# A change to a kernel

A Trainium2 kernel in raw Bass. Each change is traced through the code before it is run; then its result is given, and at the end why.

## The inputs

The reference program's inputs, by name, type and shape:

~~~text
x: float32 [8, 128, 512]
itok_B_0_23: int32 [8]
L0_cond_W: float32 [512, 512]
L0_cond_b: float32 [512]
L0_cond_lora_As: float32 [32, 512, 16]
L0_cond_lora_Bs: float32 [32, 16, 512]
L0_ffn_base_w: float32 [512, 512]
L0_ffn_base_b: float32 [512]
L0_ffn_A: float32 [64, 512]
L0_ffn_B: float32 [16, 512, 64]
L0_ffn_router_w: float32 [16, 512]
~~~

## The kernel

This version passes the check below. Parts that the changes do not touch are left out, as marked.

~~~python
from contextlib import ExitStack
import concourse.bass as bass
from concourse import mybir
F32 = mybir.dt.float32
F32R = mybir.dt.float32r
I32 = mybir.dt.int32
ALU = mybir.AluOpType
ACT = mybir.ActivationFunctionType
AX_X = mybir.AxisListType.X
P = 128
NT = 8
D = 512
KC = D // P
R = 16
RH = 64
E = 16
SMALL = RH + E
W2N = D + SMALL
MVN = R + W2N
MVA = MVN + R
W2H = W2N // 2
MVH = MVN // 2
BANK = 512
GN = E * RH
GC = GN // P
GH = GC // 2
SLOTS = 32
AL = 2 * KC * R
LORA_SCALE = 2.0
DELTA_SCALE = 0.5
TOPW_EPS = 1e-6
HR = 4 * R
HT = HR + 2
NB = 3
FOLDS = (1, 0, 2, 3)
W_LEFT, W_RIGHT = slice(0, D // 2), slice(D // 2, D)
W2_LEFT, W2_RIGHT = slice(D, D + W2H), slice(D + W2H, D + W2N)
WARM_UP = 11
ACT_TABLES = 2
def adaln_ffn_kernel(nc, x_t, x_n, w_cat, tables, slots, b1, b2, experts, out):
    with ExitStack() as ctx:
        def sb(name, shape, dt=F32):
            return ctx.enter_context(nc.sbuf_tensor(name, shape, dt))
        def bank(name, shape=(P, D)):
            return ctx.enter_context(nc.psum_tensor(name, list(shape), F32))
        def sem(name):
            return ctx.enter_context(nc.semaphore(name))
# ... lines 48 to 50 left out
        w_raw = w_raw_all[:, :].rearrange("p (k n) -> p k n", k=KC)
        lora_raw = sb("lora_raw", [P, NT, AL])
        exp_raw_all = sb("exp_raw_all", [P, GC * D])
        exp_raw = exp_raw_all[:, :].rearrange("p (c n) -> p c n", c=GC)
        slot_row = sb("slot_row", [1, NT], I32)
        b1_col = sb("b1_col", [P, KC])
        b2_row = sb("b2_row", [1, D])
        w_hi_all = sb("w_hi_all", [P, KC * (D + W2N)], F32R)
        w_lo_all = sb("w_lo_all", [P, KC * (D + W2N)], F32R)
        w_hi = w_hi_all[:, :].rearrange("p (k n) -> p k n", k=KC)
# ... lines 61 to 65 left out
        c_hi = sb("c_hi", [P, W2N], F32R)
        c_lo = sb("c_lo", [P, W2N], F32R)
        bias_part = sb("bias_part", [P, W2N])
        bp_hi = sb("bp_hi", [P, W2N], F32R)
        bp_lo = sb("bp_lo", [P, W2N], F32R)
        bias_hi = sb("bias_hi", [HT, W2N], F32R)
        low_row = sb("low_row", [HT, 1])
        c_stack = sb("c_stack", [HT, NT, W2N], F32R)
        e_hi = sb("e_hi", [P, GC, D], F32R)
        e_lo = sb("e_lo", [P, GC, D], F32R)
        x_hi = sb("x_hi", [P, 2, KC, P], F32R)
        x_lo = sb("x_lo", [P, 2, KC, P], F32R)
        ident = sb("ident", [P, P])
        ones = sb("ones", [P, P], F32R)
        zeros = e_hi[:, 0, 0:2 * P]
        h_stack = sb("h_stack", [P, HT])
        ht = sb("ht", [HT, 2, P], F32R)
        h_first = sb("h_first", [P, P])
        ht_first_hi = sb("ht_first_hi", [P, P], F32R)
        ht_first_lo = sb("ht_first_lo", [P, P], F32R)
        routed = sb("routed", [P, 2, SMALL])
        neg_max = sb("neg_max", [P, 1])
        probs = sb("probs", [P, E + 8])
# ... lines 89 to 100 left out
        spill = nc.dram_tensor("spill", (NT, 2, GC, P), F32, kind="Internal").ap()
        pairs = [bank(f"pair{n}", (P, 2 * BANK)) for n in range(4)]
        ps_c = pairs[1]
        ps_b = pairs[2]
        ps_z = pairs[0:2]
        ps_d = [pairs[2][:, 0:BANK], pairs[2][:, BANK:]]
        ps_warm = pairs[3][:, BANK:BANK + 2 * P]
        ps_ht = pairs[3][0:HT, 0:P]
        ps_ht_first = pairs[3][:, 0:P]
        ps_rt = pairs[3][0:SMALL, P:2 * P]
        rest = pairs[3][:, BANK:BANK + E + 8]
        picked = pairs[3][:, BANK + 2 * E:BANK + 3 * E]
        ps_last = [ps_d[1][:, 0:D // 2], pairs[0][:, 0:D // 2]]
        def w2_cols(ps):
            return ps[:, BANK - W2H:BANK + W2H]
        a_cols = (slice(0, R), slice(MVN, MVA))
        z_lora = (BANK - MVH, BANK + MVH - R)
        z_small = (BANK - MVH + R, BANK - MVH)
# ... lines 119 to 128 left out
        in_b = sem("in_b")
# ... lines 130 to 133 left out
        stacked_bias = sem("stacked_bias")
# ... lines 135 to 149 left out
        ch_done = sem("ch_done")
        cl_done = sem("cl_done")
        bias_step = sem("bias_step")
# ... lines 153 to 155 left out
        bh_done = sem("bh_done")
        bias_rows = sem("bias_rows")
        eh_done = sem("eh_done")
        el_pool_done = sem("el_pool_done")
        el_done = sem("el_done")
        warm = sem("warm")
        pe_warm = sem("pe_warm")
        consts = sem("consts")
        low_row_set = sem("low_row_set")
        xh_done = sem("xh_done")
        lah_done = sem("lah_done")
        xl_early = sem("xl_early")
# ... lines 168 to 170 left out
        hh_done = sem("hh_done")
        hl_done = sem("hl_done")
        pe_ht = sem("pe_ht")
        ht_done = sem("ht_done")
        ht_first_done = sem("ht_first_done")
        pe_z = sem("pe_z")
        small_done = sem("small_done")
        max_done = sem("max_done")
# ... lines 179 to 198 left out
        def _(sp):
            def load_w(k):
                sp.dma_start(w_raw[:, k, :], w_cat[k]).then_inc(in_w[k], 16)
            for n, cols in enumerate((W2_LEFT, W2_RIGHT)):
                sp.dma_start(w_raw[:, 0, cols], w_cat[0, :, cols]).then_inc(in_w2_side[n], 16)
            for k in range(1, KC):
                load_w(k)
            sp.dma_start(b1_col[:, :], b1).then_inc(in_b, 16)
            sp.dma_start(b2_row[:, :], b2).then_inc(in_b, 16)
            sp.dma_start(xt_raw[:, 0:2, :], x_t[:, 0:2, :]).then_inc(in_xt[0], 16)
            sp.wait_ge(in_slots, 16)
            for t in range(NT - ACT_TABLES):
                slot = sp.value_load(slot_row[0:1, t:t + 1], min_val=0, max_val=SLOTS - 1)
                src = tables[bass.ds(slot, 1), :, :].rearrange("o p n -> p (o n)")
                sp.dma_start(lora_raw[:, t, :], src).then_inc(in_lora, 16)
            def load_experts(q):
                js = slice(q * GC // 4, (q + 1) * GC // 4)
                sp.dma_start(exp_raw[:, js, :], experts[:, js, :]).then_inc(in_exp[q], 16)
            def load_residual(q):
                ts = slice(2 * q, 2 * q + 2)
                sp.dma_start(xn[:, ts, :], x_n[:, ts, :]).then_inc(in_xn[q], 16)
# ... lines 220 to 227 left out
            def stack_rows(t):
                for part, done, row in ((c_hi, ch_done, 0), (c_lo, cl_done, 2 * R)):
                    sp.wait_ge(done, 1)
                    sp.dma_start(c_stack[row:row + 2 * R, t, :].bitcast(F32),
                                 part[R * t:R * t + R, :].unsqueeze(1).to_broadcast([R, 2, W2N]).bitcast(F32)
                                 ).then_inc(stacked[t], 16)
            for t in range(1, 3):
                stack_rows(t)
            sp.wait_ge(bias_rows, 1)
            sp.dma_start(c_stack[HR:HT, 2:NT, :].bitcast(F32),
                         c_stack[HR:HT, 1:2, :].to_broadcast([2, NT - 2, W2N]).bitcast(F32)
                         ).then_inc(stacked_bias, 16)
            for t in range(3, 5):
                stack_rows(t)
            def spread_routing(t):
                b = t % NB
                sp.wait_ge(wc_done, t + 1)
                sp.dma_start(spill[t].rearrange("a j n -> (a j) n"), weight_cols[:, b, :]).then_inc(spilled[b], 16)
                sp.wait_ge(rt_done, t + 1)
                sp.dma_start(hidden[RH:P, b, :], hidden[0:RH, b, :]).then_inc(doubled[b], 16)
                sp.wait_ge(spilled[b], 16 * (t // NB + 1))
                if t >= NB:
                    sp.wait_ge(g_done, 2 * (t - NB) + 2)
                for a in range(2):
                    sp.dma_start(weight_rows[a * RH:(a + 1) * RH, b, :, :],
                                 spill[t, a].partition_broadcast(RH)).then_inc(spread[b], 16)
            def store(t):
                sp.wait_ge(out_done, t + 1)
                sp.dma_start(out[t], xn[:, t, :]).then_inc(stored, 16)
# ... lines 257 to 276 left out
        def _(pool):
            pool.dma_start(slot_row[:, :], slots).then_inc(in_slots, 16)
            pool.memset(ident[:, :], 0.0).then_inc(consts, 1)
            pool.wait_ge(consts, 1)
            pool.affine_select(out=ident[:, :], in_=ident[:, :], compare_op=ALU.not_equal, fill=1.0,
                               base=0, pattern=[[-1, P]], channel_multiplier=1).then_inc(consts, 1)
            pool.memset(ones[:, :].bitcast(F32), 1.0).then_inc(consts, 1)
            pool.memset(probs[:, E:E + 8], -1.0).then_inc(consts, 1)
            pool.memset(h_stack[:, HR:HT], 1.0).then_inc(consts, 1)
            pool.memset(h_first[:, :], 0.0).then_inc(consts, 1)
            def x_lo_part(t):
                par = t % 2
                pool.wait_ge(xh_done, t + 1)
                pool.tensor_tensor(x_lo[:, par].rearrange("p k n -> p (k n)"), xt_raw[:, t, :],
                                   x_hi[:, par].rearrange("p k n -> p (k n)").bitcast(F32),
                                   ALU.subtract).then_inc(x_done, 1)
            def lora_a_parts(t):
                cols = a_cols[t % 2]
                la = lora_raw[:, t, 0:KC * R].rearrange("p (k r) -> p k r", k=KC)
                pool.wait_ge(in_lora, 16 * NT)
                if t >= 2:
                    pool.wait_ge(pe_first, t - 1)
                pool.tensor_copy(p_hi[:, :, cols], la).then_inc(lah_done, 1)
                pool.wait_ge(lah_done, t + 1)
                pool.tensor_tensor(p_lo[:, :, cols], la, p_hi[:, :, cols].bitcast(F32),
                                   ALU.subtract).then_inc(x_done, 1)
            def split_experts_lo(q):
                js = slice(q * GC // 4, (q + 1) * GC // 4)
                pool.wait_ge(eh_done, q + 1)
                pool.tensor_tensor(e_lo[:, js, :], exp_raw[:, js, :], e_hi[:, js, :].bitcast(F32),
                                   ALU.subtract).then_inc(el_pool_done, 1)
            pool.wait_ge(ph_done, 1)
            lora_a_parts(0)
            lora_a_parts(1)
            x_lo_part(2)
            lora_a_parts(2)
            split_experts_lo(2)
            x_lo_part(3)
            lora_a_parts(3)
            split_experts_lo(3)
            for t in range(4, NT):
                x_lo_part(t)
                lora_a_parts(t)
        @block.scalar
        def _(act):
            for n, cols in enumerate((W_LEFT, W_RIGHT)):
                act.dma_start(w_raw[:, 0, cols], w_cat[0, :, cols]).then_inc(in_w_side[n], 16)
            act.wait_ge(in_w_side[0], 16)
            nc.scalar.activation(w_hi[:, 0, W_LEFT], w_raw[:, 0, W_LEFT], ACT.Copy).then_inc(wh_left, 1)
            act.wait_ge(in_w_side[1], 16)
            nc.scalar.activation(w_hi[:, 0, W_RIGHT], w_raw[:, 0, W_RIGHT], ACT.Copy).then_inc(wh_done, 1)
            act.wait_ge(in_slots, 16)
            for t in range(NT - ACT_TABLES, NT):
# ... lines 330 to 335 left out
            def x_hi_part(t):
                par = t % 2
                if t >= 2:
                    act.wait_ge(pe_x, t - 1)
                nc.scalar.activation(x_hi[:, par].rearrange("p k n -> p (k n)"), xt_raw[:, t, :],
                                     ACT.Copy).then_inc(xh_done, 1)
            def split_experts(q):
                js = slice(q * GC // 4, (q + 1) * GC // 4)
                act.wait_ge(in_exp[q], 16)
                nc.scalar.activation(e_hi[:, js, :], exp_raw[:, js, :], ACT.Copy).then_inc(eh_done, 1)
            def folded_hi(n):
                act.wait_ge(pe_p, n + 1)
                nc.scalar.activation(p_hi[:, FOLDS[n], R:MVN], w2_cols(pairs[FOLDS[n]]),
                                     ACT.Copy).then_inc(ph_done, 1)
# ... lines 350 to 353 left out
            nc.scalar.activation(lb_hi[:, :, :].rearrange("p k (t r) -> p t k r", t=NT),
                                 lora_raw[:, :, KC * R:AL].rearrange("p t (k r) -> p t k r", k=KC),
                                 ACT.Copy).then_inc(lbh_done, 1)
            for n in range(KC):
                folded_hi(n)
            act.wait_ge(pe_warm, 1)
            split_experts(0)
            split_experts(1)
            act.wait_ge(bias_step, KC + 1)
            nc.scalar.activation(bp_hi[:, :], bias_part[:, :], ACT.Copy).then_inc(bph_done, 1)
            act.wait_ge(pe_c, 1)
            nc.scalar.activation(c_hi[:, :], w2_cols(ps_c), ACT.Copy).then_inc(ch_done, 1)
            def lora_first():
                z = z_lora[0]
                act.wait_ge(pe_first, 1)
                act.wait_ge(consts, 6)
                nc.scalar.activation(h_first[:, 0:R], ps_z[0][:, z:z + R], ACT.Copy,
                                     scale=LORA_SCALE).then_inc(hh_done, 1)
            def lora_first_t():
                act.wait_ge(pe_ht, 1)
                nc.scalar.activation(ht_first_hi[:, :], ps_ht_first, ACT.Copy).then_inc(ht_done, 1)
            h_parts = h_stack[:, 0:HR].rearrange("p (a r b) -> p a b r", a=2, b=2)
            def lora_hi(t):
                z = z_lora[t % 2]
                act.wait_ge(pe_first, t + 1)
                if t >= 2:
                    act.wait_ge(pe_ht, t)
                src = ps_z[t % 2][:, z:z + R].unsqueeze(1).to_broadcast([P, 2, R])
                nc.scalar.activation(h_parts[:, :, 0, :].bitcast(F32R), src, ACT.Copy, scale=LORA_SCALE).then_inc(hh_done, 1)
            def lora_t(t):
                act.wait_ge(pe_ht, t + 1)
                if t >= 3:
                    act.wait_ge(pe_z, t - 1)
                nc.scalar.activation(ht[:, t % 2, :], ps_ht, ACT.Copy).then_inc(ht_done, 1)
            def exps(t):
                act.wait_ge(small_done, t + 1)
                act.wait_ge(max_done, t + 1)
                if t >= 1:
                    act.wait_ge(picked_done, t)
                    act.wait_ge(den0_done, t)
                else:
                    act.wait_ge(consts, 6)
                nc.scalar.activation(probs[:, 0:E], routed[:, t % 2, RH:SMALL], ACT.Exp,
                                     bias=neg_max[:, 0:1],
                                     accum_out=prob_sum[:, 0:1]).then_inc(exp_done, 1)
            def routing_rows(t):
                b = t % NB
                act.wait_ge(pe_rt, t + 1)
                if t >= NB:
                    act.wait_ge(spilled[b], 16 * (t // NB))
                    act.wait_ge(g_done, 2 * (t - NB) + 2)
                nc.scalar.activation(weight_cols[:, b, :], ps_rt[RH:SMALL, :], ACT.Copy).then_inc(wc_done, 1)
                nc.scalar.activation(hidden[0:RH, b, :], ps_rt[0:RH, :], ACT.Copy).then_inc(rt_done, 1)
            def g_hi(t, half):
                js = slice(half * GH, (half + 1) * GH)
                act.wait_ge(g_done, 2 * t + half + 1)
                if t >= 2:
                    act.wait_ge(pe_d, t - 1)
                nc.scalar.activation(gt_hi[:, t % 2, js, :], g[:, js, :], ACT.Copy).then_inc(gh_done, 1)
            lora_first()
            split_experts(2)
            lora_first_t()
            act.wait_ge(pe_bias, 1)
            nc.scalar.activation(bias_hi[HR:HT, :], w2_cols(ps_b)[HR:HT, :], ACT.Copy).then_inc(bh_done, 1)
            act.wait_ge(in_xt[1], 16)
            x_hi_part(2)
            lora_hi(1)
            exps(0)
            lora_t(1)
            x_hi_part(3)
            split_experts(3)
            lora_hi(2)
# ... lines 426 to 452 left out
        @block.vector
        def _(dve):
            nc.vector.memset(zeros.bitcast(F32), 0.0).then_inc(warm, 1)
            nc.vector.memset(low_row[HR:HT, :], -1.0).then_inc(low_row_set, 1)
            dve.wait_ge(low_row_set, 1)
            nc.vector.memset(low_row[HR:HR + 1, :], 0.0).then_inc(low_row_set, 1)
            def first_block_hi(n, cols):
                dve.wait_ge(in_w2_side[n], 16)
                nc.vector.tensor_copy(w_hi[:, 0, cols], w_raw[:, 0, cols]).then_inc(wh_first, 1)
            def first_block_lo(cols, done):
                nc.vector.tensor_tensor(w_lo[:, 0, cols], w_raw[:, 0, cols], w_hi[:, 0, cols].bitcast(F32),
                                        ALU.subtract).then_inc(done, 1)
            first_block_hi(0, W2_LEFT)
            dve.wait_ge(wh_first, 1)
# ... lines 467 to 474 left out
            for k in range(1, KC):
# ... lines 476 to 481 left out
                nc.vector.tensor_tensor(w_lo[:, k, 0:D], w_raw[:, k, 0:D], w_hi[:, k, 0:D].bitcast(F32),
                                        ALU.subtract).then_inc(wl_done, 1)
            def x_lo_early(t):
                dve.wait_ge(xh_done, t + 1)
                nc.vector.tensor_tensor(x_lo[:, t].rearrange("p k n -> p (k n)"), xt_raw[:, t, :],
                                        x_hi[:, t].rearrange("p k n -> p (k n)").bitcast(F32),
                                        ALU.subtract).then_inc(xl_early, 1)
            def bias_part_of(k):
                if k == 0:
                    dve.wait_ge(in_b, 32)
                    nc.vector.tensor_scalar(bias_part[:, :], w_raw[:, 0, D:], b1_col[:, 0:1], None,
                                            ALU.mult).then_inc(bias_step, 1)
                    dve.wait_ge(bias_step, 1)
                    nc.vector.tensor_tensor(bias_part[0:1, SMALL:], bias_part[0:1, SMALL:], b2_row[0:1, :],
                                            ALU.add).then_inc(bias_step, 1)
                else:
                    dve.wait_ge(bias_step, k + 1)
                    nc.vector.scalar_tensor_tensor(out=bias_part[:, :], in0=w_raw[:, k, D:],
                                                   scalar=b1_col[:, k:k + 1], in1=bias_part[:, :],
                                                   op0=ALU.mult, op1=ALU.add).then_inc(bias_step, 1)
            def folded_lo(n):
                dve.wait_ge(ph_done, n + 1)
                m = FOLDS[n]
                nc.vector.tensor_tensor(p_lo[:, m, R:MVN], w2_cols(pairs[m]),
                                        p_hi[:, m, R:MVN].bitcast(F32), ALU.subtract).then_inc(pl_done, 1)
            def split_experts_lo(q):
                js = slice(q * GC // 4, (q + 1) * GC // 4)
                dve.wait_ge(eh_done, q + 1)
                nc.vector.tensor_tensor(e_lo[:, js, :], exp_raw[:, js, :], e_hi[:, js, :].bitcast(F32),
                                        ALU.subtract).then_inc(el_done, 1)
            x_lo_early(0)
            x_lo_early(1)
# ... lines 514 to 527 left out
            nc.vector.tensor_tensor(bp_lo[:, :], bias_part[:, :], bp_hi[:, :].bitcast(F32),
                                    ALU.subtract).then_inc(bpl_done, 1)
            dve.wait_ge(ch_done, 1)
            nc.vector.tensor_tensor(c_lo[:, :], w2_cols(ps_c), c_hi[:, :].bitcast(F32),
                                    ALU.subtract).then_inc(cl_done, 1)
            def lora_first_lo():
                dve.wait_ge(ht_done, 1)
                nc.vector.tensor_tensor(ht_first_lo[:, :], ps_ht_first, ht_first_hi[:, :].bitcast(F32),
                                        ALU.subtract).then_inc(ht_first_done, 1)
            def stack_bias():
                dve.wait_ge(bh_done, 1)
                dve.wait_ge(low_row_set, 2)
                nc.vector.scalar_tensor_tensor(out=c_stack[HR:HT, 1, :], in0=bias_hi[HR:HT, :].bitcast(F32),
                                               scalar=low_row[HR:HT, 0:1], in1=w2_cols(ps_b)[HR:HT, :],
                                               op0=ALU.mult, op1=ALU.add).then_inc(bias_rows, 1)
            h_parts = h_stack[:, 0:HR].rearrange("p (a r b) -> p a b r", a=2, b=2)
            def lora_lo(t):
                z = z_lora[t % 2]
                dve.wait_ge(hh_done, t + 1)
                nc.vector.scalar_tensor_tensor(
                    out=h_parts[:, :, 1, :].bitcast(F32R),
                    in0=ps_z[t % 2][:, z:z + R].unsqueeze(1).to_broadcast([P, 2, R]),
                    scalar=LORA_SCALE, in1=h_parts[:, :, 0, :],
                    op0=ALU.mult, op1=ALU.subtract).then_inc(hl_done, 1)
            def read_z(t):
                par = t % 2
                dve.wait_ge(pe_z, t + 1)
                if t >= 2:
                    dve.wait_ge(pe_rt, t - 1)
                if t >= 1:
                    dve.wait_ge(exp_done, t)
                nc.vector.tensor_copy(routed[:, par, :],
                                      ps_z[par][:, z_small[par]:z_base[par]]).then_inc(small_done, 1)
                dve.wait_ge(small_done, t + 1)
                nc.vector.tensor_reduce(neg_max[:, :], routed[:, par, RH:SMALL], AX_X, ALU.max,
                                        negate=True).then_inc(max_done, 1)
                dve.wait_ge(in_xn[t // 2], 16)
                nc.vector.tensor_tensor(xn[:, t, :], ps_z[par][:, z_base[par]:z_base[par] + D], xn[:, t, :],
                                        ALU.add).then_inc(acc_done, 1)
            def route(t):
                dve.wait_ge(consts, 6)
                dve.wait_ge(exp_done, t + 1)
                nc.vector.max(top8[:, :], probs[:, :]).then_inc(top_done, 1)
                dve.wait_ge(top_done, t + 1)
                nc.vector.memset(top8[:, 2:8], -1.0).then_inc(top_cut, 1)
                nc.vector.tensor_scalar(den0[:, :], prob_sum[:, :], TOPW_EPS, top8[:, 0:1],
                                        ALU.mult, ALU.add).then_inc(den0_done, 1)
                dve.wait_ge(top_cut, t + 1)
                nc.vector.match_replace(rest, top8[:, :], probs[:, :], 0.0).then_inc(rest_done, 1)
                dve.wait_ge(den0_done, t + 1)
                nc.vector.tensor_scalar(den[:, :], den0[:, :], top8[:, 1:2], -1.0 / DELTA_SCALE,
                                        ALU.add, ALU.mult).then_inc(den_done, 1)
                dve.wait_ge(rest_done, t + 1)
                nc.vector.tensor_tensor(picked, rest[:, 0:E], probs[:, 0:E],
                                        ALU.subtract).then_inc(picked_done, 1)
                dve.wait_ge(den_done, t + 1)
                nc.vector.reciprocal(rden[:, :], den[:, :]).then_inc(rden_done, 1)
                dve.wait_ge(picked_done, t + 1)
                dve.wait_ge(rden_done, t + 1)
                nc.vector.tensor_scalar(routed[:, t % 2, RH:SMALL].rearrange("p (a j) -> p j a", a=2),
                                        picked.rearrange("p (j a) -> p j a", a=2), rden[:, 0:1],
                                        None, ALU.mult).then_inc(weights_done, 1)
            def weigh(t, half):
                b = t % NB
                js = slice(half * GH, (half + 1) * GH)
                if half == 0:
                    dve.wait_ge(doubled[b], 16 * (t // NB + 1))
                    dve.wait_ge(spread[b], 32 * (t // NB + 1))
                    if t == 0:
                        dve.wait_ge(el_done, 2)
                        dve.wait_ge(el_pool_done, 2)
                if t >= 1:
                    dve.wait_ge(gh_done, 2 * (t - 1) + half + 1)
                    dve.wait_ge(gl_done, 2 * (t - 1) + half + 1)
                nc.vector.tensor_tensor(g[:, js, :], weight_rows[:, b, js, :],
                                        hidden[:, b, :].unsqueeze(1).to_broadcast([P, GH, P]),
                                        ALU.mult).then_inc(g_done, 1)
            def g_lo(t, half):
                js = slice(half * GH, (half + 1) * GH)
                dve.wait_ge(gh_done, 2 * t + half + 1)
                nc.vector.tensor_tensor(gt_lo[:, t % 2, js, :], g[:, js, :],
                                        gt_hi[:, t % 2, js, :].bitcast(F32),
                                        ALU.subtract).then_inc(gl_done, 1)
            def finish(t):
                dve.wait_ge(pe_d, t + 1)
                dve.wait_ge(acc_done, t + 1)
                nc.vector.tensor_tensor(xn[:, t, :], ps_d[t % 2], xn[:, t, :], ALU.add).then_inc(out_done, 1)
            split_experts_lo(0)
            lora_first_lo()
            stack_bias()
            lora_lo(1)
            read_z(0)
# ... lines 620 to 654 left out
        def _(pe):
            def mm(out_ap, lhs, rhs, first, last):
                return nc.tensor.matmul(out_ap, lhs, rhs, start=first, stop=last)
            def halves(pair, lo_col, border, lhs, rhs, first, last):
                mm(pair[:, lo_col:BANK], lhs, rhs[:, 0:border], first, last)
                n = rhs.shape[-1] - border
                return mm(pair[:, BANK:BANK + n], lhs, rhs[:, border:], first, last)
# ... lines 662 to 665 left out
            def fold_pass(m, k, lhs, rhs, first, last):
                return halves(pairs[m], BANK - W2H, W2H, lhs[:, k, m * P:(m + 1) * P],
                              rhs[:, k, D:], first, last)
            def fold_quarter(m, lhs, rhs, out_cols, cols, first):
                mm(pairs[m][:, out_cols], lhs[:, 0, m * P:(m + 1) * P], rhs[:, 0, cols], first, False)
# ... lines 671 to 695 left out
            def fold_last(m):
                fold_pass(m, KC - 1, w_hi, w_hi, False, False)
                fold_pass(m, KC - 1, w_hi, w_lo, False, False)
                fold_pass(m, KC - 1, w_lo, w_hi, False, True).then_inc(pe_p, 1)
# ... lines 700 to 713 left out
            def x_first(t):
                if t < 2:
                    pe.wait_ge(xl_early, t + 1)
                    pe.wait_ge(x_done, t + 1)
                else:
                    pe.wait_ge(x_done, 2 * t)
                if t >= 2:
                    pe.wait_ge(acc_done, t - 1)
                elif t == 1:
                    pe.wait_ge(cl_done, 1)
                out_cols, cols = first_half[t % 2]
                x_side(t, out_cols, cols).then_inc(pe_first, 1)
            def x_other(t):
                out_cols, cols = other_half[t % 2]
                x_side(t, out_cols, cols).then_inc(pe_x, 1)
            def x_side(t, out_cols, cols):
                par = t % 2
                for k in range(KC):
                    if t == 0 and k == 0:
                        pe.wait_ge(pl_done, KC)
                    for n, (lhs, rhs) in enumerate(((x_hi, p_hi), (x_hi, p_lo), (x_lo, p_hi))):
                        last = mm(ps_z[par][:, out_cols], lhs[:, par, k, :], rhs[:, k, cols],
                                  k == 0 and n == 0, k == KC - 1 and n == 2)
                return last
            def bias():
                pe.wait_ge(consts, 6)
                pe.wait_ge(bph_done, 1)
                pe.wait_ge(bpl_done, 1)
                halves(ps_b, BANK - W2H, W2H, ones[:, :], bp_hi[:, :], True, False)
                halves(ps_b, BANK - W2H, W2H, ones[:, :], bp_lo[:, :], False, True).then_inc(pe_bias, 1)
            def lora_first_transpose():
                pe.wait_ge(hh_done, 1)
                pe.wait_ge(consts, 6)
                nc.tensor.transpose(ps_ht_first, h_first[:, :], ident[:, :]).then_inc(pe_ht, 1)
            def lora_first_product():
                border = BANK - z_small[0]
                def part(lhs, rhs, last):
                    nc.tensor.matmul(ps_z[0][:, z_small[0]:BANK], lhs, rhs[:, 0:border],
                                     start=False, stop=last, skip_group_check=True)
                    return nc.tensor.matmul(ps_z[0][:, BANK:BANK + W2N - border], lhs, rhs[:, border:],
                                            start=False, stop=last, skip_group_check=True)
                pe.wait_ge(ht_done, 1)
                pe.wait_ge(ch_done, 1)
                part(ht_first_hi[:, :], c_hi, False)
                pe.wait_ge(cl_done, 1)
                part(ht_first_hi[:, :], c_lo, False)
                pe.wait_ge(ht_first_done, 1)
                part(ht_first_lo[:, :], c_hi, False)
                pe.wait_ge(bias_rows, 1)
                part(ones[HR:HT, :], c_stack[HR:HT, 1, :], True).then_inc(pe_z, 1)
            def lora_transpose(t):
                pe.wait_ge(hh_done, t + 1)
                pe.wait_ge(hl_done, t)
                pe.wait_ge(ht_done, t)
                if t == 1:
                    pe.wait_ge(ht_first_done, 1)
                if t >= 2:
                    pe.wait_ge(rt_done, t - 1)
                nc.tensor.transpose(ps_ht, h_stack[:, :], ident[:, :]).then_inc(pe_ht, 1)
            def lora_product(t):
                par = t % 2
                pe.wait_ge(ht_done, t + 1)
                pe.wait_ge(stacked[t], 32)
                if t == 1:
                    pe.wait_ge(bias_rows, 1)
                else:
                    pe.wait_ge(stacked_bias, 16)
                border = BANK - z_small[par]
                nc.tensor.matmul(ps_z[par][:, z_small[par]:BANK], ht[:, par, :], c_stack[:, t, 0:border],
                                 start=False, stop=True, skip_group_check=True)
                nc.tensor.matmul(ps_z[par][:, BANK:BANK + W2N - border], ht[:, par, :], c_stack[:, t, border:],
                                 start=False, stop=True, skip_group_check=True).then_inc(pe_z, 1)
            def routing_transpose(t):
                pe.wait_ge(weights_done, t + 1)
                if t >= 1:
                    pe.wait_ge(rt_done, t)
                pe.wait_ge(ht_done, min(t + 2, NT))
                nc.tensor.transpose(ps_rt, routed[:, t % 2, :], ident[:, :]).then_inc(pe_rt, 1)
            def experts_product(t, chunks, out_ap, cols):
                par = t % 2
                for c in chunks:
                    if c in (0, GH):
                        pe.wait_ge(gh_done, 2 * t + (1 if c == 0 else 2))
                        pe.wait_ge(gl_done, 2 * t + (1 if c == 0 else 2))
                    for n, (lhs, rhs) in enumerate(((gt_hi, e_hi), (gt_hi, e_lo), (gt_lo, e_hi))):
                        last = mm(out_ap, lhs[:, par, c, :], rhs[:, c, cols],
                                  c == 0 and n == 0, c == GC - 1 and n == 2)
                if chunks[-1] == GC - 1:
                    last.then_inc(pe_d, 1)
            def iteration(t):
                def experts_part(*chunks):
                    experts_product(t, chunks, ps_d[t % 2], slice(0, D))
                if t + 4 < NT:
                    x_other(t + 4)
                if t >= 2:
                    pe.wait_ge(out_done, t - 1)
                experts_part(0)
                if t + 4 < NT:
                    lora_transpose(t + 4)
                experts_part(1, 2, 3)
                if t + NB < NT:
                    routing_transpose(t + NB)
                experts_part(4, 5)
                if t + 4 < NT:
                    lora_product(t + 4)
                experts_part(6)
                if t + 5 < NT:
                    x_first(t + 5)
                experts_part(7)
# ... lines 823 to 842 left out
            routing_transpose(2)
            pe.wait_ge(eh_done, 4)
            pe.wait_ge(el_done, 2)
            pe.wait_ge(el_pool_done, 2)
            for t in range(NT - 1):
                iteration(t)
            pe.wait_ge(acc_done, NT - 1)
# ... lines 850 to 852 left out
def kernel(x, itok_B_0_23, L0_cond_W, L0_cond_b, L0_cond_lora_As, L0_cond_lora_Bs, L0_ffn_base_w,
# ... lines 854 to 875 left out
    aps = [nc.dram_tensor(n, v.shape, mybir.dt.from_np(v.dtype), kind="ExternalInput").ap()
           for n, v in arrays.items()]
    out = nc.dram_tensor("out", (NT, P, D), F32, kind="ExternalOutput").ap()
# ... lines 879 to 882 left out
~~~

## The check

Each version is built for the chip and then run in the instruction-level simulator with its race detector on. The run must end, and the outputs must be finite and agree with the reference within bounds. A version can fail by a data race, a semaphore race, a deadlock, NaN or inf, wrong values, a read of memory that it has not written, or a refusal by the build. The simulator fills memory that was never written with NaN and refuses most reads of bytes that still belong to an earlier tile.

## Change 1, to the kernel above

~~~diff
--- before.py
+++ after.py
@@ -31,11 +31,13 @@
 TOPW_EPS = 1e-6
 HR = 4 * R
 HT = HR + 2
+F_AGAIN, F_LOW, F_BIAS = 32, 64, 96
+FT = F_BIAS + 2
 NB = 3
 FOLDS = (1, 0, 2, 3)
 W_LEFT, W_RIGHT = slice(0, D // 2), slice(D // 2, D)
 W2_LEFT, W2_RIGHT = slice(D, D + W2H), slice(D + W2H, D + W2N)
-WARM_UP = 11
+WARM_UP = 14
 ACT_TABLES = 2
 def adaln_ffn_kernel(nc, x_t, x_n, w_cat, tables, slots, b1, b2, experts, out):
     with ExitStack() as ctx:
@@ -54,7 +56,7 @@
         exp_raw = exp_raw_all[:, :].rearrange("p (c n) -> p c n", c=GC)
         slot_row = sb("slot_row", [1, NT], I32)
         b1_col = sb("b1_col", [P, KC])
-        b2_row = sb("b2_row", [1, D])
+        b2_rows = sb("b2_rows", [P, W2N])
         w_hi_all = sb("w_hi_all", [P, KC * (D + W2N)], F32R)
         w_lo_all = sb("w_lo_all", [P, KC * (D + W2N)], F32R)
         w_hi = w_hi_all[:, :].rearrange("p (k n) -> p k n", k=KC)
@@ -68,9 +70,10 @@
         bias_part = sb("bias_part", [P, W2N])
         bp_hi = sb("bp_hi", [P, W2N], F32R)
         bp_lo = sb("bp_lo", [P, W2N], F32R)
-        bias_hi = sb("bias_hi", [HT, W2N], F32R)
-        low_row = sb("low_row", [HT, 1])
-        c_stack = sb("c_stack", [HT, NT, W2N], F32R)
+        bias_hi = sb("bias_hi", [FT, W2N], F32R)
+        low_row = sb("low_row", [FT, 1])
+        c_stack = sb("c_stack", [FT, NT, W2N], F32R)
+        c_first = c_stack[:, 0, :]
         e_hi = sb("e_hi", [P, GC, D], F32R)
         e_lo = sb("e_lo", [P, GC, D], F32R)
         x_hi = sb("x_hi", [P, 2, KC, P], F32R)
@@ -81,8 +84,7 @@
         h_stack = sb("h_stack", [P, HT])
         ht = sb("ht", [HT, 2, P], F32R)
         h_first = sb("h_first", [P, P])
-        ht_first_hi = sb("ht_first_hi", [P, P], F32R)
-        ht_first_lo = sb("ht_first_lo", [P, P], F32R)
+        ht_first = sb("ht_first", [FT, P], F32R)
         routed = sb("routed", [P, 2, SMALL])
         neg_max = sb("neg_max", [P, 1])
         probs = sb("probs", [P, E + 8])
@@ -106,7 +108,7 @@
         ps_d = [pairs[2][:, 0:BANK], pairs[2][:, BANK:]]
         ps_warm = pairs[3][:, BANK:BANK + 2 * P]
         ps_ht = pairs[3][0:HT, 0:P]
-        ps_ht_first = pairs[3][:, 0:P]
+        ps_ht_first = pairs[3][0:FT, 0:P]
         ps_rt = pairs[3][0:SMALL, P:2 * P]
         rest = pairs[3][:, BANK:BANK + E + 8]
         picked = pairs[3][:, BANK + 2 * E:BANK + 3 * E]
@@ -161,7 +163,9 @@
         warm = sem("warm")
         pe_warm = sem("pe_warm")
         consts = sem("consts")
-        low_row_set = sem("low_row_set")
+        first_set = sem("first_set")
+        first_high = sem("first_high")
+        first_low = sem("first_low")
         xh_done = sem("xh_done")
         lah_done = sem("lah_done")
         xl_early = sem("xl_early")
@@ -172,7 +176,6 @@
         hl_done = sem("hl_done")
         pe_ht = sem("pe_ht")
         ht_done = sem("ht_done")
-        ht_first_done = sem("ht_first_done")
         pe_z = sem("pe_z")
         small_done = sem("small_done")
         max_done = sem("max_done")
@@ -204,7 +207,8 @@
             for k in range(1, KC):
                 load_w(k)
             sp.dma_start(b1_col[:, :], b1).then_inc(in_b, 16)
-            sp.dma_start(b2_row[:, :], b2).then_inc(in_b, 16)
+            sp.wait_ge(first_set, 1)
+            sp.dma_start(b2_rows[0:1, SMALL:], b2).then_inc(in_b, 16)
             sp.dma_start(xt_raw[:, 0:2, :], x_t[:, 0:2, :]).then_inc(in_xt[0], 16)
             sp.wait_ge(in_slots, 16)
             for t in range(NT - ACT_TABLES):
@@ -234,8 +238,8 @@
             for t in range(1, 3):
                 stack_rows(t)
             sp.wait_ge(bias_rows, 1)
-            sp.dma_start(c_stack[HR:HT, 2:NT, :].bitcast(F32),
-                         c_stack[HR:HT, 1:2, :].to_broadcast([2, NT - 2, W2N]).bitcast(F32)
+            sp.dma_start(c_stack[HR:HT, 1:NT, :].bitcast(F32),
+                         c_first[F_BIAS:FT, :].unsqueeze(1).to_broadcast([2, NT - 1, W2N]).bitcast(F32)
                          ).then_inc(stacked_bias, 16)
             for t in range(3, 5):
                 stack_rows(t)
@@ -283,7 +287,6 @@
             pool.memset(ones[:, :].bitcast(F32), 1.0).then_inc(consts, 1)
             pool.memset(probs[:, E:E + 8], -1.0).then_inc(consts, 1)
             pool.memset(h_stack[:, HR:HT], 1.0).then_inc(consts, 1)
-            pool.memset(h_first[:, :], 0.0).then_inc(consts, 1)
             def x_lo_part(t):
                 par = t % 2
                 pool.wait_ge(xh_done, t + 1)
@@ -308,13 +311,12 @@
             pool.wait_ge(ph_done, 1)
             lora_a_parts(0)
             lora_a_parts(1)
-            x_lo_part(2)
-            lora_a_parts(2)
+            for t in range(2, 5):
+                x_lo_part(t)
+                lora_a_parts(t)
             split_experts_lo(2)
-            x_lo_part(3)
-            lora_a_parts(3)
             split_experts_lo(3)
-            for t in range(4, NT):
+            for t in range(5, NT):
                 x_lo_part(t)
                 lora_a_parts(t)
         @block.scalar
@@ -358,20 +360,23 @@
                 folded_hi(n)
             act.wait_ge(pe_warm, 1)
             split_experts(0)
-            split_experts(1)
-            act.wait_ge(bias_step, KC + 1)
+            act.wait_ge(bias_step, KC)
             nc.scalar.activation(bp_hi[:, :], bias_part[:, :], ACT.Copy).then_inc(bph_done, 1)
             act.wait_ge(pe_c, 1)
             nc.scalar.activation(c_hi[:, :], w2_cols(ps_c), ACT.Copy).then_inc(ch_done, 1)
+            act.wait_ge(first_set, 2)
+            for row in (0, F_AGAIN):
+                nc.scalar.activation(c_first[row:row + R, :], w2_cols(ps_c)[0:R, :], ACT.Copy).then_inc(first_high, 1)
             def lora_first():
                 z = z_lora[0]
                 act.wait_ge(pe_first, 1)
-                act.wait_ge(consts, 6)
-                nc.scalar.activation(h_first[:, 0:R], ps_z[0][:, z:z + R], ACT.Copy,
-                                     scale=LORA_SCALE).then_inc(hh_done, 1)
+                act.wait_ge(first_set, 6)
+                src = ps_z[0][:, z:z + R].unsqueeze(1).to_broadcast([P, 2, R])
+                nc.scalar.activation(h_first[:, :].rearrange("p (a n) -> p a n", a=2)[:, :, 0:R].bitcast(F32R), src,
+                                     ACT.Copy, scale=LORA_SCALE).then_inc(hh_done, 1)
             def lora_first_t():
                 act.wait_ge(pe_ht, 1)
-                nc.scalar.activation(ht_first_hi[:, :], ps_ht_first, ACT.Copy).then_inc(ht_done, 1)
+                nc.scalar.activation(ht_first[:, :], ps_ht_first, ACT.Copy).then_inc(ht_done, 1)
             h_parts = h_stack[:, 0:HR].rearrange("p (a r b) -> p a b r", a=2, b=2)
             def lora_hi(t):
                 z = z_lora[t % 2]
@@ -392,7 +397,7 @@
                     act.wait_ge(picked_done, t)
                     act.wait_ge(den0_done, t)
                 else:
-                    act.wait_ge(consts, 6)
+                    act.wait_ge(consts, 5)
                 nc.scalar.activation(probs[:, 0:E], routed[:, t % 2, RH:SMALL], ACT.Exp,
                                      bias=neg_max[:, 0:1],
                                      accum_out=prob_sum[:, 0:1]).then_inc(exp_done, 1)
@@ -411,14 +416,15 @@
                     act.wait_ge(pe_d, t - 1)
                 nc.scalar.activation(gt_hi[:, t % 2, js, :], g[:, js, :], ACT.Copy).then_inc(gh_done, 1)
             lora_first()
-            split_experts(2)
+            split_experts(1)
             lora_first_t()
             act.wait_ge(pe_bias, 1)
-            nc.scalar.activation(bias_hi[HR:HT, :], w2_cols(ps_b)[HR:HT, :], ACT.Copy).then_inc(bh_done, 1)
+            nc.scalar.activation(bias_hi[F_BIAS:FT, :], w2_cols(ps_b)[F_BIAS:FT, :], ACT.Copy).then_inc(bh_done, 1)
             act.wait_ge(in_xt[1], 16)
             x_hi_part(2)
             lora_hi(1)
             exps(0)
+            split_experts(2)
             lora_t(1)
             x_hi_part(3)
             split_experts(3)
@@ -453,9 +459,13 @@
         @block.vector
         def _(dve):
             nc.vector.memset(zeros.bitcast(F32), 0.0).then_inc(warm, 1)
-            nc.vector.memset(low_row[HR:HT, :], -1.0).then_inc(low_row_set, 1)
-            dve.wait_ge(low_row_set, 1)
-            nc.vector.memset(low_row[HR:HR + 1, :], 0.0).then_inc(low_row_set, 1)
+            nc.vector.memset(b2_rows[:, :], 0.0).then_inc(first_set, 1)
+            nc.vector.memset(c_first.bitcast(F32), 0.0).then_inc(first_set, 1)
+            nc.vector.memset(h_first[:, :], 0.0).then_inc(first_set, 1)
+            nc.vector.memset(low_row[F_BIAS:FT, :], -1.0).then_inc(first_set, 1)
+            dve.wait_ge(first_set, 4)
+            nc.vector.memset(h_first[:, F_BIAS:FT], 1.0).then_inc(first_set, 1)
+            nc.vector.memset(low_row[F_BIAS:F_BIAS + 1, :], 0.0).then_inc(first_set, 1)
             def first_block_hi(n, cols):
                 dve.wait_ge(in_w2_side[n], 16)
                 nc.vector.tensor_copy(w_hi[:, 0, cols], w_raw[:, 0, cols]).then_inc(wh_first, 1)
@@ -489,16 +499,12 @@
             def bias_part_of(k):
                 if k == 0:
                     dve.wait_ge(in_b, 32)
-                    nc.vector.tensor_scalar(bias_part[:, :], w_raw[:, 0, D:], b1_col[:, 0:1], None,
-                                            ALU.mult).then_inc(bias_step, 1)
-                    dve.wait_ge(bias_step, 1)
-                    nc.vector.tensor_tensor(bias_part[0:1, SMALL:], bias_part[0:1, SMALL:], b2_row[0:1, :],
-                                            ALU.add).then_inc(bias_step, 1)
+                    dve.wait_ge(first_set, 1)
                 else:
-                    dve.wait_ge(bias_step, k + 1)
-                    nc.vector.scalar_tensor_tensor(out=bias_part[:, :], in0=w_raw[:, k, D:],
-                                                   scalar=b1_col[:, k:k + 1], in1=bias_part[:, :],
-                                                   op0=ALU.mult, op1=ALU.add).then_inc(bias_step, 1)
+                    dve.wait_ge(bias_step, k)
+                nc.vector.scalar_tensor_tensor(out=bias_part[:, :], in0=w_raw[:, k, D:], scalar=b1_col[:, k:k + 1],
+                                               in1=(b2_rows if k == 0 else bias_part)[:, :],
+                                               op0=ALU.mult, op1=ALU.add).then_inc(bias_step, 1)
             def folded_lo(n):
                 dve.wait_ge(ph_done, n + 1)
                 m = FOLDS[n]
@@ -530,15 +536,20 @@
             dve.wait_ge(ch_done, 1)
             nc.vector.tensor_tensor(c_lo[:, :], w2_cols(ps_c), c_hi[:, :].bitcast(F32),
                                     ALU.subtract).then_inc(cl_done, 1)
+            dve.wait_ge(first_high, 1)
+            nc.vector.tensor_tensor(c_first[F_LOW:F_LOW + R, :], w2_cols(ps_c)[0:R, :],
+                                    c_first[0:R, :].bitcast(F32), ALU.subtract).then_inc(first_low, 1)
             def lora_first_lo():
-                dve.wait_ge(ht_done, 1)
-                nc.vector.tensor_tensor(ht_first_lo[:, :], ps_ht_first, ht_first_hi[:, :].bitcast(F32),
-                                        ALU.subtract).then_inc(ht_first_done, 1)
+                z = z_lora[0]
+                dve.wait_ge(hh_done, 1)
+                nc.vector.scalar_tensor_tensor(out=h_first[:, F_AGAIN:F_AGAIN + R].bitcast(F32R),
+                                               in0=ps_z[0][:, z:z + R], scalar=LORA_SCALE, in1=h_first[:, 0:R],
+                                               op0=ALU.mult, op1=ALU.subtract).then_inc(hl_done, 1)
             def stack_bias():
                 dve.wait_ge(bh_done, 1)
-                dve.wait_ge(low_row_set, 2)
-                nc.vector.scalar_tensor_tensor(out=c_stack[HR:HT, 1, :], in0=bias_hi[HR:HT, :].bitcast(F32),
-                                               scalar=low_row[HR:HT, 0:1], in1=w2_cols(ps_b)[HR:HT, :],
+                dve.wait_ge(first_set, 6)
+                nc.vector.scalar_tensor_tensor(out=c_first[F_BIAS:FT, :], in0=bias_hi[F_BIAS:FT, :].bitcast(F32),
+                                               scalar=low_row[F_BIAS:FT, 0:1], in1=w2_cols(ps_b)[F_BIAS:FT, :],
                                                op0=ALU.mult, op1=ALU.add).then_inc(bias_rows, 1)
             h_parts = h_stack[:, 0:HR].rearrange("p (a r b) -> p a b r", a=2, b=2)
             def lora_lo(t):
@@ -565,7 +576,7 @@
                 nc.vector.tensor_tensor(xn[:, t, :], ps_z[par][:, z_base[par]:z_base[par] + D], xn[:, t, :],
                                         ALU.add).then_inc(acc_done, 1)
             def route(t):
-                dve.wait_ge(consts, 6)
+                dve.wait_ge(consts, 5)
                 dve.wait_ge(exp_done, t + 1)
                 nc.vector.max(top8[:, :], probs[:, :]).then_inc(top_done, 1)
                 dve.wait_ge(top_done, t + 1)
@@ -594,8 +605,7 @@
                     dve.wait_ge(doubled[b], 16 * (t // NB + 1))
                     dve.wait_ge(spread[b], 32 * (t // NB + 1))
                     if t == 0:
-                        dve.wait_ge(el_done, 2)
-                        dve.wait_ge(el_pool_done, 2)
+                        dve.wait_ge(el_done, 1)
                 if t >= 1:
                     dve.wait_ge(gh_done, 2 * (t - 1) + half + 1)
                     dve.wait_ge(gl_done, 2 * (t - 1) + half + 1)
@@ -612,8 +622,8 @@
                 dve.wait_ge(pe_d, t + 1)
                 dve.wait_ge(acc_done, t + 1)
                 nc.vector.tensor_tensor(xn[:, t, :], ps_d[t % 2], xn[:, t, :], ALU.add).then_inc(out_done, 1)
+            lora_first_lo()
             split_experts_lo(0)
-            lora_first_lo()
             stack_bias()
             lora_lo(1)
             read_z(0)
@@ -721,6 +731,8 @@
                     pe.wait_ge(acc_done, t - 1)
                 elif t == 1:
                     pe.wait_ge(cl_done, 1)
+                    pe.wait_ge(first_high, 2)
+                    pe.wait_ge(first_low, 1)
                 out_cols, cols = first_half[t % 2]
                 x_side(t, out_cols, cols).then_inc(pe_first, 1)
             def x_other(t):
@@ -736,37 +748,31 @@
                                   k == 0 and n == 0, k == KC - 1 and n == 2)
                 return last
             def bias():
-                pe.wait_ge(consts, 6)
+                pe.wait_ge(consts, 5)
                 pe.wait_ge(bph_done, 1)
                 pe.wait_ge(bpl_done, 1)
                 halves(ps_b, BANK - W2H, W2H, ones[:, :], bp_hi[:, :], True, False)
                 halves(ps_b, BANK - W2H, W2H, ones[:, :], bp_lo[:, :], False, True).then_inc(pe_bias, 1)
             def lora_first_transpose():
                 pe.wait_ge(hh_done, 1)
-                pe.wait_ge(consts, 6)
-                nc.tensor.transpose(ps_ht_first, h_first[:, :], ident[:, :]).then_inc(pe_ht, 1)
+                pe.wait_ge(hl_done, 1)
+                pe.wait_ge(first_set, 5)
+                pe.wait_ge(consts, 5)
+                nc.tensor.transpose(ps_ht_first, h_first[:, 0:FT], ident[:, :]).then_inc(pe_ht, 1)
             def lora_first_product():
                 border = BANK - z_small[0]
-                def part(lhs, rhs, last):
-                    nc.tensor.matmul(ps_z[0][:, z_small[0]:BANK], lhs, rhs[:, 0:border],
-                                     start=False, stop=last, skip_group_check=True)
-                    return nc.tensor.matmul(ps_z[0][:, BANK:BANK + W2N - border], lhs, rhs[:, border:],
-                                            start=False, stop=last, skip_group_check=True)
                 pe.wait_ge(ht_done, 1)
-                pe.wait_ge(ch_done, 1)
-                part(ht_first_hi[:, :], c_hi, False)
-                pe.wait_ge(cl_done, 1)
-                part(ht_first_hi[:, :], c_lo, False)
-                pe.wait_ge(ht_first_done, 1)
-                part(ht_first_lo[:, :], c_hi, False)
+                pe.wait_ge(first_high, 2)
+                pe.wait_ge(first_low, 1)
                 pe.wait_ge(bias_rows, 1)
-                part(ones[HR:HT, :], c_stack[HR:HT, 1, :], True).then_inc(pe_z, 1)
+                nc.tensor.matmul(ps_z[0][:, z_small[0]:BANK], ht_first[:, :], c_first[:, 0:border],
+                                 start=False, stop=True, skip_group_check=True)
+                nc.tensor.matmul(ps_z[0][:, BANK:BANK + W2N - border], ht_first[:, :], c_first[:, border:],
+                                 start=False, stop=True, skip_group_check=True).then_inc(pe_z, 1)
             def lora_transpose(t):
                 pe.wait_ge(hh_done, t + 1)
-                pe.wait_ge(hl_done, t)
+                pe.wait_ge(hl_done, t + 1)
                 pe.wait_ge(ht_done, t)
-                if t == 1:
-                    pe.wait_ge(ht_first_done, 1)
                 if t >= 2:
                     pe.wait_ge(rt_done, t - 1)
                 nc.tensor.transpose(ps_ht, h_stack[:, :], ident[:, :]).then_inc(pe_ht, 1)
@@ -774,14 +780,11 @@
                 par = t % 2
                 pe.wait_ge(ht_done, t + 1)
                 pe.wait_ge(stacked[t], 32)
-                if t == 1:
-                    pe.wait_ge(bias_rows, 1)
-                else:
-                    pe.wait_ge(stacked_bias, 16)
+                pe.wait_ge(stacked_bias, 16)
                 border = BANK - z_small[par]
-                nc.tensor.matmul(ps_z[par][:, z_small[par]:BANK], ht[:, par, :], c_stack[:, t, 0:border],
+                nc.tensor.matmul(ps_z[par][:, z_small[par]:BANK], ht[:, par, :], c_stack[0:HT, t, 0:border],
                                  start=False, stop=True, skip_group_check=True)
-                nc.tensor.matmul(ps_z[par][:, BANK:BANK + W2N - border], ht[:, par, :], c_stack[:, t, border:],
+                nc.tensor.matmul(ps_z[par][:, BANK:BANK + W2N - border], ht[:, par, :], c_stack[0:HT, t, border:],
                                  start=False, stop=True, skip_group_check=True).then_inc(pe_z, 1)
             def routing_transpose(t):
                 pe.wait_ge(weights_done, t + 1)
@@ -795,6 +798,8 @@
                     if c in (0, GH):
                         pe.wait_ge(gh_done, 2 * t + (1 if c == 0 else 2))
                         pe.wait_ge(gl_done, 2 * t + (1 if c == 0 else 2))
+                    if t == 0 and c in (GH, GH + 2):
+                        pe.wait_ge(el_pool_done, (c - GH) // 2 + 1)
                     for n, (lhs, rhs) in enumerate(((gt_hi, e_hi), (gt_hi, e_lo), (gt_lo, e_hi))):
                         last = mm(out_ap, lhs[:, par, c, :], rhs[:, c, cols],
                                   c == 0 and n == 0, c == GC - 1 and n == 2)
@@ -843,7 +848,6 @@
             routing_transpose(2)
             pe.wait_ge(eh_done, 4)
             pe.wait_ge(el_done, 2)
-            pe.wait_ge(el_pool_done, 2)
             for t in range(NT - 1):
                 iteration(t)
             pe.wait_ge(acc_done, NT - 1)
~~~

### Trace

1. The diff in order.
 - Constants: F_AGAIN=32, F_LOW=64, F_BIAS=96, FT=98, WARM_UP 11 to 14.
 - `b2_row` becomes `b2_rows` [128,592]. `bias_hi`, `low_row` and `c_stack` grow to 98 partitions, and `c_first` is `c_stack[:, 0, :]`.
 - `ht_first` [98,128] replaces two tiles, and `ps_ht_first` shrinks to 98 rows.
 - Semaphores: `first_set`, `first_high`, `first_low` in; `low_row_set`, `ht_first_done` out.
 - SP: the b2 load waits, and the bias-row DMA has a new source and fills slots 1..7.
 - Pool: one `consts` increment fewer; expert splits moved after t=4.
 - ACT: `bias_step` KC, two copies into `c_first`, duplicated `h_first`, expert splits moved.
 - DVE: six memsets, fused bias step, c_first low part, new `lora_first_lo`, looser `weigh(0)` waits, order swap.
 - PE: extra waits, one 98-row product, `hl_done` t+1, `stacked_bias` for all t, `el_pool_done` moved into chunks 4 and 6.

2. Do the `first_set` values name the right writes? All six increments come from DVE: b2_rows 1, c_first 2, h_first 3, low_row 4, then `dve.wait_ge(first_set, 4)`, h_first[:,96:98] 5, low_row[96:97] 6. The two later memsets overlap earlier ones, and the wait at 4 separates them. SP needs b2_rows (1), ACT needs c_first (2), and `lora_first` and `stack_bias` use 6. PE uses 5, the ones columns. The Trainium skill page "TensorE: Matmul & The Clock Gate" calls the ACT/DVE queues strict FIFO, and a single engine raises the count.

3. Does `consts` still reach its waits? Pool increments for ident, affine_select, ones, probs and h_stack: 5. Every printed wait of 6 became 5, except that of `lora_first`, which became `first_set` 6. `h_first` is now zeroed by DVE.

4. Is the fused bias correct? k=0 gives w*b1[:,0]+b2_rows, where only row 0 from column 80 holds b2 (512 columns, 592-80=512). `in_b` 32 covers both loads. k=1 waits 1, k=3 waits 3, giving 4 increments, and ACT waits KC=4. Summing over partitions through `ones` adds b2 once. The part of DVE before `bp_lo` is left out; `bph_done`, if waited there, follows 4.

5. Does the one-product algebra hold? The `h_first` view has a=2, n=64, so ACT writes columns 0..15 and 64..79 with the high part. DVE writes 32..47 with 2*z minus the high part, after `hh_done` 1. Columns 96, 97 are 1. The others are zero. `c_first` rows: 0..15 high, 32..47 high, 64..79 low, 96 and 97 bias. The sum is hi*hi + lo*hi + hi*lo + bias, as intended. Row 96 has scalar 0, so it rounds the bias; row 97 has -1, so it holds bias minus `bias_hi`. `ps_b` holds the same sum on every partition, so reading 96:98 is valid. All 98 rows of both operands are written, leaving no NaN.

6. Are the operands legal? Start partitions are 0, 32, 64, 96 with 16 or 2 rows. The c_first low subtract has one PSUM input and one SBUF input at quadrant 0. `stack_bias` has its SBUF input and pointer scalar both at 96 and one PSUM input. The transpose writes [98,128] into bank 6 (pair 3, first half). Matmul widths: border=512-224=288 and 592-288=304, each inside one bank. K=98 on both operands. `c_stack` is sliced 0:66 for later tiles, matching `ht`.

7. Are `c_first` writes ordered? ACT writes after `first_set` 2; DVE writes row 64 after `first_high` 1; bias rows come after 6. PE waits `first_high` 2, `first_low` 1, `bias_rows` 1. The SP broadcast reads rows 96:98 after `bias_rows` and writes rows 64:66 of slots 1..7, disjoint from the rows 0..63 of `stack_rows`. `lora_product(1)` now waits `stacked_bias` 16, whose issue depends on nothing from that product.

8. Is PSUM pair 1 safe? PE overwrites it in `x_first(1)`, which waits `cl_done`, `first_high` 2, `first_low` 1, so all readers are done. But ACT's two copies of `w2_cols(ps_c)[0:R, :]` follow `ch_done`, and DVE's `c_lo` subtract starts on `ch_done` too. Both read banks 2 and 3, quadrant 0, with nothing between them. DVE's second subtract can also meet ACT's row-32 copy. The Trainium skill's PSUM page says read against read on one bank and quadrant raises PSUM_COLLISION on silicon. The check counts two unordered accesses and bank conflicts. Two reads change no bytes; whether the simulator flags a pair of reads is not shown by the text. This stays open as a real exposure.

9. Other PSUM: `lora_first_lo` reads pair 0 bank 0 after `hh_done` 1, once ACT's read is complete. PE's product into it follows `ht_done`, which follows `pe_ht`, which follows `hl_done` 1. With `ht_first_done` gone, only ACT reads `ps_ht_first`, and `lora_transpose(1)` waits `ht_done` 1.

10. `hl_done` counts: first is 1, `lora_lo(1)` makes 2; `lora_transpose(1)` waits 2, t=4 waits 5, t=7 waits 8. These match.

11. Can the moved splits deadlock? Pool `x_lo_part(4)` needs `xh_done` 5, hence `pe_x` 3 (if the left-out ACT lines call `x_hi_part(4)`); `lora_a_parts(4)` needs `pe_first` 3. `iteration(0)` begins with `x_other(4)` and later `x_first(5)`, so tiles 2 and 3 and `x_first(4)` belong to the left-out prologue. `x_first(4)` waits `x_done` 8, reached before the pool splits (2+2+2+2). The PE wait for `el_pool_done` now lies in iteration 0 at c=4 (1, chunks 4 and 5) and c=6 (2, chunks 6 and 7). ACT's splits keep order 0,1,2,3, so `eh_done` indices hold. No cycle in the printed lines.

12. `weigh(0)` waits only `el_done` 1. The declaration of `g` is left out. If it reuses `exp_raw`, g is 8*128=1024 floats, equal to chunks 0 and 1 of 512, exactly split 0. Placement of `gt_hi`, `gt_lo` is left out too, so a lost transitive guard cannot be judged. PE still waits `el_done` 2 before chunk 0.

13. Space: b2_rows adds 320 bytes and one 512-byte tile goes; per-partition use falls.

14. Weighing: algebra, counts and waits close. The riskiest new access is ACT's repeated read of `ps_c` beside DVE's `c_lo` read; against PE's rewrite it is closed by `pe.wait_ge(first_high, 2)` in `x_first(1)`, but read against read is unordered. Second is the hidden alias behind `el_done` 1. The forecast is a pass, with a race report as the main alternative.

Verdict before the run: it passes the check (chance of passing: 66 in 100).

### Result

The version failed with a data race.

~~~text
PsumBankConflict: PSUM bank conflict (core 0): DVE READ(pair1) and the earlier Activation READ(pair1) both use PSUM bank 2, partitions 0-31, and nothing orders them: the earlier instruction is Activation instruction #21 and engine DVE is only synchronized with Activation instructions through #19.
Prior Instruction I-397 : ACT Activation out=[dt.float32r@c_stack_set+151552:[[4736, 16], [1, 592]]] in=[dt.float32@pair1_set+216:[[1024, 16], [1, 592]], 0, 1, 0] func=ActivationFunctionType.Copy  update:S[first_high]++1
Current Instruction I-647 : DVE TensorTensor wait:S[ch_done]>=1 out=[dt.float32r@c_lo_set:[[592, 128], [1, 592]]] in=[dt.float32@pair1_set+216:[[1024, 128], [1, 592]], dt.float32@c_hi_set:[[592, 128], [1, 592]]] op=AluOpType.subtract  update:S[cl_done]++1
~~~

## Trying a fix

Step 8 found it: DVE's `c_lo` subtract, released by `ch_done`, meets ACT's instruction #21 in pair1 bank 2, partitions 0-31; DVE is synchronized through #19. The repair must put both DVE reads after both ACT copies, so `first_high` 2 is awaited before `c_lo`.

~~~diff
--- before.py
+++ after.py
@@ -535,7 +535,7 @@
                                     ALU.subtract).then_inc(bpl_done, 1)
             dve.wait_ge(ch_done, 1)
+            dve.wait_ge(first_high, 2)
             nc.vector.tensor_tensor(c_lo[:, :], w2_cols(ps_c), c_hi[:, :].bitcast(F32),
                                     ALU.subtract).then_inc(cl_done, 1)
-            dve.wait_ge(first_high, 1)
             nc.vector.tensor_tensor(c_first[F_LOW:F_LOW + R, :], w2_cols(ps_c)[0:R, :],
                                     c_first[0:R, :].bitcast(F32), ALU.subtract).then_inc(first_low, 1)
~~~

Both ACT copies into `c_first` complete before either DVE subtract reads pair 1, and the count 2 is exactly their sum. Past the `c_hi` copy, whose `ch_done` DVE has already awaited, the copies need only `first_set` 2, which DVE raised in its opening memsets, so the wait closes no cycle. The remaining risk is a second fault behind this one, chiefly the left-out placement of `g` under the looser `el_done` wait; a pass is more likely. Chance of passing: 79 in 100.

The patched version passed the check.

The pass confirms that awaiting `first_high` 2 before both DVE subtracts orders them after ACT's copies; the patched version was not run on a chip. The patch cures the fault. The try's "must" is too strong for `c_lo`: ACT could instead await `cl_done` before its loop, but the later subtract would then still need an order against ACT's row-32 copy, such as `first_high` 2. Removing the old `first_high` 1 wait was not tested alone.

## Why change 1 failed

The Trainium skill's PSUM page decides the case: two engines on one bank and quadrant must be ordered, reads against reads included. Before the change the `c_hi` copy was ACT's one printed read of pair 1 between `pe_c` and PE's rewrite in `x_first(1)`, so `ch_done` covered it.

On a chip. The harm needs the reads to overlap in time: the page reports ScalarE-read with VectorE-read raising `PSUM_COLLISION`, with colliding readers mostly getting wrong data. Whether this kernel's timing overlaps was not run.

The trace in hindsight. Step 8 found the exact pair: "Both read banks 2 and 3, quadrant 0, with nothing between them." It then left the matter open because "Two reads change no bytes", and step 14 forecast a pass. The assumption was that the checker might ignore read against read. The page it cited already says that such reads collide. Step 8 also said that the check counts bank conflicts; the printed list of failures does not name them, but the result reports one as a data race, so that sentence held.

Step 14 rightly limits `pe.wait_ge(first_high, 2)` to PE's rewrite and says that read against read is unordered; its forecast of a pass was wrong.

Step 13 holds: `ht_first` (512 bytes) replaces two 512-byte tiles and `b2_rows` grows from 2048 to 2368 bytes. The net of these is 192 bytes less per partition.

The possible alias behind `el_done` 1 is no shown fault; the patched version leaves that wait alone and passes.

To carry over. When a change adds another PSUM read after the instruction whose semaphore releases a second engine, check that the release covers the added read too. Two reads by different engines in one bank and quadrant need an order just as a write does.
